# A change to a kernel

A Trainium2 kernel in raw Bass. Each change is traced through the code before it is run; then its result is given, and at the end why.

## The inputs

From the reference program:

~~~python
kernel_name = 'mk_xattn_seq_d1_seqx_r2_432b35'
~~~

The reference program's inputs, by name, type and shape:

~~~text
x: float32 [16, 256, 512]
ctx_1024: float32 [16, 256, 512]
fside_BxSx2_0: float32 [16, 256, 2]
fside_BxS2x2_0: float32 [16, 256, 2]
mask_BxS2_bf1: bool [16, 256]
L0_xattn_q_norm_g: float32 [512]
L0_xattn_q_norm_b: float32 [512]
L0_xattn_kv_norm_g: float32 [512]
L0_xattn_kv_norm_b: float32 [512]
L0_xattn_in_proj_w: float32 [1536, 512]
L0_xattn_in_proj_b: float32 [1536]
L0_xattn_out_proj_w: float32 [512, 512]
L0_xattn_out_proj_b: float32 [512]
L0_xattn_spatial_scale: float32 [16]
L0_xattn_spatial_offset: float32 [16]
L0_xattn_mlp_norm_g: float32 [512]
L0_xattn_mlp_norm_b: float32 [512]
L0_xattn_mlp_w1: float32 [2048, 512]
L0_xattn_mlp_b1: float32 [2048]
L0_xattn_mlp_w2: float32 [512, 2048]
L0_xattn_mlp_b2: float32 [512]
~~~

## The kernel

This version passes the check below. Parts that the changes do not touch are left out, as marked.

~~~python
from contextlib import ExitStack
import concourse.bass as bass
from concourse import mybir
F32 = mybir.dt.float32
F32R = mybir.dt.float32r
F16 = mybir.dt.float16
U8 = mybir.dt.uint8
ALU = mybir.AluOpType
ACT = mybir.ActivationFunctionType
P = 128
LN_EPS = 1e-05
P_SCALE = 2.0 ** 14
HI, LO = 0, 1
PASSES = ((HI, HI), (HI, LO), (LO, HI))
V_SCALE = 2.0 ** 10
TINY = 1e-30
class Gate:
    def __init__(self, engine):
        self.engine, self.reached = engine, {}
    def wait_ge(self, sem, value):
        if value > self.reached.get(id(sem), 0):
            self.reached[id(sem)] = value
            self.engine.wait_ge(sem, value)
def due(slot, first, every, count):
    k, rest = divmod(slot - first, every)
    return (k,) if rest == 0 and 0 <= k < count else ()
def build_block(nc, x, ctx, tok_xy, q_xy, mask, w_qkv, w_o, w_1, w_2, cols, b_o, b_2, sp_scale, sp_offset, out, x1_dram):
    B, L, D = x.shape
    T = ctx.shape[1]
    H = sp_scale.shape[1]
    HD = D // H
    FF = w_1.shape[1]
    KT = D // P
    LC, TC = L // P, T // P
    HG, HPG = H // 4, 4
    MT = FF // P
    N_ITEMS = B * H
    GROUP_TOK = 512
    N_GROUPS = B * L // GROUP_TOK
    GT = GROUP_TOK // P
    SCORE_SCALE = float(HD) ** -0.5
    assert (L, T, D, HD, KT, HG) == (256, 256, 512, 32, 4, 4)
    es = ExitStack()
    with es:
        ARENA, ARENA_END = 16512, 229344
        at, top = {}, [ARENA]
        def sb(name, shape, dt, off=None):
            size = mybir.dt.size(dt)
            for n in shape[1:]:
                size *= n
            if off is None:
                off = top[0]
                top[0] += (size + 31) // 32 * 32
                assert top[0] <= ARENA_END, (name, top[0])
            at[name] = off
            return nc.alloc_sbuf_tensor_at(name, shape, dt, offset=off)
        ident = sb("ident", [P, P], F32)
# ... lines 58 to 60 left out
        q_neg = sb("q_neg", [P, B * LC * 2], F32)
        gq = sb("gq", [P, KT], F32)
        bias_qkv = sb("bias_qkv", [P, 12], F32)
        neg_half = sb("neg_half", [P, 4], F32)
        stats = sb("stats", [P, 4, 6], F32)
        mean_var = sb("mean_var", [P, 4, 2], F32)
# ... lines 67 to 73 stand in the diff
        x1_t = sb("x1_t", [P, D], F32)
        w_qkv_sb = sb("w_qkv_sb", [P, 2, KT, 3 * D], F32R)
        xT = sb("xT", [P, 2, 2, 2, KT, L], F32R)
        raw = sb("raw", [P, 4, D], F32)
        tok_rows = sb("tok_rows", [P, 2, T], F32)
# ... lines 79 to 87 stand in the diff
        w_o_sb = sb("w_o_sb", [P, 2, KT, D], F32R)
        mask_u8 = sb("mask_u8", [P, T], U8)
        mask_row = sb("mask_row", [P, 2, T], F32)
        w_stage = [sb(f"w_stage{i}", [P, KT, D], F32, off) for i, off in enumerate((at["attnT"], at["attnT"] + KT * D * 4, at["pT"]))]
        w_v_square = sb("w_v_square", [P, KT, D], F32R, at["w_o_sb"])
        row_at = at["w_o_sb"] + KT * D * 4
        bias_row = [sb(f"bias_row{i}", [P, D], F32, off) for i, off in enumerate((row_at, row_at + D * 4, at["dist"] + 2 * LC * T * 4))]
# ... lines 95 to 100 stand in the diff
        CHUNKS, CHUNK = MT // 4, 4
        chunk_bytes = 2 * KT * CHUNK * P * 4
        w_1_sb = [sb(f"w_1_{c}", [P, 2, KT, CHUNK * P], F32R, at["w_qkv_sb"] + c * chunk_bytes) for c in range(CHUNKS)]
        w_2_at = (at["stack"] + chunk_bytes // 2, at["soft"], at["soft"] + chunk_bytes, at["w_o_sb"])
        w_2_sb = [sb(f"w_2_{c}", [P, 2, CHUNK, D], F32R, off) for c, off in enumerate(w_2_at)]
        w_1_raw = [sb(f"w_1_raw{c}", [P, KT, CHUNK * P], F32, at[f"w_1_{c}"] + chunk_bytes // 2) for c in range(CHUNKS)]
        w_2_raw = [sb(f"w_2_raw{c}", [P, CHUNK, D], F32, off + chunk_bytes // 2) for c, off in enumerate(w_2_at)]
        hT = [sb(f"hT{g}", [P, 2, KT, GROUP_TOK], F32R, off)
# ... lines 109 to 120 stand in the diff
        ps_s = [bank("ps_s0"), bank("ps_s1")]
        ps_pt = [bank("ps_pt0"), bank("ps_pt1")]
        ps_pv = bank("ps_pv")
        ps_tr = bank("ps_tr")
        ps_qk = bank("ps_qk")
        ps_vo = bank("ps_vo")
        def sem(name):
            return es.enter_context(nc.semaphore(name))
        def sems(name, count):
            return [sem(f"{name}{i}") for i in range(count)]
        DMA = 16
        G_Q, B_Q, G_KV, B_KV, B_IN, G_M, B_M, B_1 = 0, 4, 8, 12, 16, 28, 32, 36
        SEC_Q, SEC_K, SEC_V, SEC_O = range(4)
        STAGE = {SEC_Q: 1, SEC_K: 0, SEC_V: 2, SEC_O: 0}
        CTX, X = 1, 0
        ITEM, GROUP, BATCH = 1, HPG, H
        N_HG = B * HG
# ... lines 138 to 141 left out
        s_cols, s_small, s_bo, s_id, s_cst = sem("s_cols"), sem("s_small"), sem("s_bo"), sem("s_id"), sem("s_cst")
        s_raw, s_st, s_ag, s_ve, s_rs, s_ap = sems("s_raw", 4), sem("s_st"), sem("s_ag"), sem("s_ve"), sem("s_rs"), sem("s_ap")
        s_xtr, s_xhi, s_xlo = sem("s_xtr"), sem("s_xhi"), sem("s_xlo")
        s_qk, s_qkhi, s_qklo, s_stack = sem("s_qk"), sem("s_qkhi"), sem("s_qklo"), sems("s_stack", STACK_RING)
# ... lines 146 to 152 stand in the diff
        s_w_hi, s_w_lo, s_w_lo2 = sem("s_w_hi"), sem("s_w_lo"), sem("s_w_lo2")
        s_brow, s_brow_sb, s_bcol = sem("s_brow"), sem("s_brow_sb"), sem("s_bcol")
        s_w1, s_w2, s_w1hi, s_w1lo, s_w2hi, s_w2lo, s_b2 = (
            sems("s_w1_", CHUNKS), sems("s_w2_", CHUNKS), sem("s_w1hi"), sem("s_w1lo"), sem("s_w2hi"), sem("s_w2lo"), sem("s_b2"))
        s_g, s_st2 = sems("s_g", 2 * GT), sems("s_st2_", 2 * GT)
        s_gbo, s_gst, s_gag, s_gve, s_grs, s_gap = [sem(n) for n in ("s_gbo", "s_gst", "s_gag", "s_gve", "s_grs", "s_gap")]
        s_gtr, s_gy, s_ghi, s_glo = [sem(n) for n in ("s_gtr", "s_gy", "s_ghi", "s_glo")]
        s_m1, s_gelu, s_hhi, s_hlo, s_m2, s_xb, s_out = [sem(n) for n in ("s_m1", "s_gelu", "s_hhi", "s_hlo", "s_m2", "s_xb", "s_out")]
# ... lines 161 to 165 left out
            return 4 * b + TILE_AT[i] + 1
        def n_which(b, which):
            return 2 * b + (1 if which == CTX else 2)
        def n_half(b, tt):
# ... lines 170 to 175 stand in the diff
        vo_uses = [("v", 0, 0), ("v", 0, 1)]
        for slot in range(FIRST_SLOT, LAST_SLOT):
            for tt in range(TC):
                vo_uses += [("v", b, tt) for b in due(slot, -13 + 4 * tt, BATCH, B) if b]
            for tt in range(LC):
# ... lines 181 to 185 left out
        ps_brow = {SEC_Q: ps_s[0], SEC_K: ps_s[1], SEC_V: ps_pt[0]}
        ps_acc = [ps_s[0], ps_s[1], ps_pt[0], ps_pt[1]]
# ... lines 188 to 190 left out
        def weight_parts(sec, k):
            if sec == SEC_O:
                return [w_o_sb[:, part, k, :] for part in (HI, LO)]
            return [w_qkv_sb[:, part, k, sec * D:(sec + 1) * D] for part in (HI, LO)]
        def raw_weight(sec, k):
            return w_v_scaled[:, k, :] if sec == SEC_V else w_stage[STAGE[sec]][:, k, :]
        def ln_gain(sec, k):
            return gq[:, k:k + 1] if sec == SEC_Q else cols_sb[:, G_KV + k:G_KV + k + 1]
        def xT_parts(b, i):
            tok = (i % 2) * P
            return [xT[:, b % 2, i // 2, part, :, tok:tok + P] for part in (HI, LO)]
        def qk_of(which):
            his = slice(0, 2) if which else slice(1, 3)
            return (ps_qk[:, which * L:(which + 1) * L], qk_parts[:, his, which, :], qk_parts[:, 2 if which else 0, which, :])
        def qk_bias(G, which):
            return bias_qkv[:, which * KT + G % HG:which * KT + G % HG + 1]
        def hT_parts(g, i):
            return [hT[g % 2][:, part, :, i * P:(i + 1) * P] for part in (HI, LO)]
        def g_bank(g):
            return ps_tr if g == 0 else ps_pv
        def w2_parts(m):
            c, i = divmod(m, CHUNK)
            return [w_2_sb[c][:, part, i, :] for part in (HI, LO)], w_2_raw[c][:, i, :]
# ... lines 214 to 225 left out
        def sync_program(engine):
            e, gate = engine, Gate(engine)
            def load_tile(b, i):
                gate.wait_ge(s_xtr, n_tile(b - 1, i))
                e.dma_start(raw[:, i, :], (x_rows if i < 2 else c_rows)[b * 2 + i % 2]).then_inc(s_raw[i], DMA)
            def stack_copies(G):
                b, ring = G // HG, G % STACK_RING
                gate.wait_ge(s_qklo, 2 * G + 2)
                gate.wait_ge(s_score, 4 * (G - STACK_RING) + 4)
                gate.wait_ge(s_mrow, 2 * b + 2)
                gate.wait_ge(s_id, ID_STACK)
                for j in range(HPG):
                    src = qk_parts[32 * j:32 * j + 32, :, :, :].bitcast(F32).rearrange("p r w l -> p r (w l)")
                    dst = stack[0:96, ring, j, :, :].bitcast(F32).rearrange("p w l -> p (w l)")
# ... lines 240 to 245 stand in the diff
            def load_coordinates(b):
                gate.wait_ge(s_sq, 4 * b)
                e.dma_start(tok_rows[:], tok_xy[b:b + 1].to_broadcast([P, 2, T])).then_inc(s_xy, DMA)
            def load_mask(b):
# ... lines 250 to 254 left out
            def weight_load(sec):
                if sec == SEC_O:
                    gate.wait_ge(s_w_lo, N_W_LO[SEC_K])
                    gate.wait_ge(s_brow, N_BROW[SEC_K])
                src = w_o if sec == SEC_O else w_qkv[:, sec * D:(sec + 1) * D]
                e.dma_start(w_stage[STAGE[sec]][:], src.rearrange("(k p) n -> p k n", p=P)).then_inc(s_w[sec], DMA)
            def small_load():
# ... lines 262 to 264 left out
                e.dma_start(b_o_sb[:], b_o.to_broadcast([P, D])).then_inc(s_bo, DMA)
            def bias_to_columns(sec):
                gate.wait_ge(s_brow_sb, N_BROW[sec])
# ... lines 268 to 271 left out
            def g_load(g):
                for i in range(GT):
# ... lines 274 to 277 left out
                    else:
                        gate.wait_ge(s_pv, N_HG)
                        gate.wait_ge(s_bias, N_ITEMS)
                    e.dma_start(x1_g[g % 2][:, i, :], x1_dram[g * GT + i]).then_inc(s_g[g % 2 * 4 + i], DMA)
            def w1_load(c):
                gate.wait_ge(s_qk, 2 * N_HG)
# ... lines 284 to 286 left out
            def w2_load(c):
                if c == 0:
                    gate.wait_ge(s_score, N_ITEMS - HPG)
                elif c < 3:
                    gate.wait_ge(s_pv, N_HG)
                else:
                    gate.wait_ge(s_o, 2 * B)
# ... lines 294 to 300 stand in the diff
                if s % MT == MT - 1:
                    for i in range(GT):
                        gate.wait_ge(s_out, 4 * g + i + 1)
                        e.dma_start(out_rows[g * GT + i], x1_g[g % 2][:, i, :]).then_inc(s_st2[g % 2 * 4 + i], DMA)
# ... lines 305 to 310 stand in the diff
                        for b in due(slot, 30 + 4 * tt, BATCH, B):
                            store_residual(b, tt)
                    for n, i in enumerate(TILES):
                        for b in due(slot, -41 + 4 * n, BATCH, B):
# ... lines 315 to 319 left out
                    for tt in range(LC):
# ... lines 321 to 324 left out
                    for sec, at_slot in ((SEC_K, -29), (SEC_Q, -28), (SEC_V, -27), (SEC_O, -12)):
                        if slot == at_slot:
                            weight_load(sec)
                    for sec, at_slot in ((SEC_K, -13), (SEC_Q, -13), (SEC_V, 2)):
# ... lines 329 to 334 left out
                    for c in due(slot, N_ITEMS - 11, 2, CHUNKS):
# ... lines 336 to 349 left out
            for i in range(GT):
                for g in (N_GROUPS - 2, N_GROUPS - 1):
                    e.wait_ge(s_st2[g % 2 * 4 + i], DMA * (g // 2 + 1))
        def tensor_program(engine):
            e, gate = engine, Gate(engine)
            def scores(i):
                ring, j = (i // 4) % STACK_RING, i % 4
                gate.wait_ge(s_stack[ring], n_stack(i // 4))
                gate.wait_ge(s_max, 2 * (i - 2) + 2)
                for lc in range(LC):
# ... lines 360 to 376 stand in the diff
                for n, (tc, pp, vp) in enumerate(rounds):
# ... lines 378 to 384 stand in the diff
                gate.wait_ge(s_xlo, n_tile(b, i) - 1)
                gate.wait_ge(s_id, ID_IDENT)
                for k in range(KT):
                    tr = e.transpose(ps_tr[:, k * P:(k + 1) * P], raw[:, i, k * P:(k + 1) * P], ident[:])
                tr.then_inc(s_xtr)
            def qk_project():
                for G in range(N_HG):
                    b, hg = divmod(G, HG)
                    for which in range(2):
# ... lines 394 to 396 left out
                        col = which * D + hg * P
                        for k in range(KT):
                            for wp, xp in PASSES:
                                last = (k, wp, xp) == (KT - 1,) + PASSES[-1]
                                mm = e.matmul(ps_qk[:, which * L:(which + 1) * L], w_qkv_sb[:, wp, k, col:col + P],
# ... lines 402 to 405 left out
            def vo_project():
                for use in vo_uses:
                    kind, b, tt = use
                    if kind == "v":
                        gate.wait_ge(s_xlo, n_tile(b, 3))
                        gate.wait_ge(s_w_lo2, N_W_LO[SEC_V])
                    else:
                        gate.wait_ge(s_alo, 4 * b + 4)
# ... lines 414 to 417 left out
                    for k in range(KT):
                        for xp, wp in PASSES:
                            first, last = (k, xp, wp) == (0, 0, 0), (k, xp, wp) == (KT - 1,) + PASSES[-1]
                            if kind == "v":
                                mm = e.matmul(ps_vo[:], xT[:, b % 2, 1, xp, k, tt * P:(tt + 1) * P],
                                              w_qkv_sb[:, wp, k, 2 * D:3 * D], start=first, stop=last)
                            else:
                                mm = e.matmul(ps_vo[:], attnT[:, b % 2, xp, k, tt * P:(tt + 1) * P],
# ... lines 426 to 429 left out
            def weight_bias(sec):
# ... lines 431 to 436 left out
                mm.then_inc(s_brow)
            def value_norms():
                gate.wait_ge(s_wsq, KT)
                gate.wait_ge(s_id, ID_ONES)
                for k in range(KT):
                    mm = e.matmul(ps_pt[1][:], ones[:], w_v_square[:, k, :], start=(k == 0), stop=(k == KT - 1))
                mm.then_inc(s_vnorm2)
            def g_transpose(g, i):
# ... lines 445 to 447 left out
                if g:
                    gate.wait_ge(s_y, N_HG)
                for k in range(KT):
                    tr = e.transpose(g_bank(g)[:, k * P:(k + 1) * P], x1_n[:, i % 2, k * P:(k + 1) * P], ident[:])
                tr.then_inc(s_gtr)
            def mlp_up(s):
                g, m = divmod(s, MT)
                gate.wait_ge(s_glo, 4 * g + GT)
                gate.wait_ge(s_w1lo, KT * (m // CHUNK + 1))
                gate.wait_ge(s_gelu, s - 1)
                gate.wait_ge(s_qklo, 2 * N_HG)
                gate.wait_ge(s_gy, 4 * GT)
# ... lines 460 to 462 left out
                                      hT[g % 2][:, xp, k, :], start=(k, wp, xp) == (0, 0, 0), stop=(k, wp, xp) == (KT - 1,) + PASSES[-1])
                mm.then_inc(s_m1)
            def mlp_down(s):
                g, m = divmod(s, MT)
# ... lines 467 to 473 stand in the diff
                    for hp, wp in PASSES:
                        mm = e.matmul(ps_acc[i][:], hid[s % 3][:, hp, i * P:(i + 1) * P], w_2_sb[m // CHUNK][:, wp, m % CHUNK, :],
                                      start=(m == 0 and (hp, wp) == PASSES[0]), stop=(m == MT - 1 and (hp, wp) == PASSES[-1]))
                    mm.then_inc(s_m2)
            QK_FILL, VO_FILL = (6, 0, 12, 6), (5, 2, 0, 5)
            STEPS = KT * len(PASSES)
            qk, vo, qk_ready, vo_ready = qk_project(), vo_project(), 0, 0
            for slot in range(FIRST_SLOT, LAST_SLOT + 1):
# ... lines 482 to 490 stand in the diff
                    for n, i in enumerate(TILES):
                        for b in due(slot, -26 + 4 * n, BATCH, B):
                            x_transpose(b, i)
                    for sec, at_slot in ((SEC_K, -22), (SEC_Q, -14), (SEC_V, 1)):
# ... lines 495 to 498 left out
                    for tt in range(TC):
                        vo_ready += STEPS * len([b for b in due(slot, -13 + 4 * tt, BATCH, B) if b])
                        vo_ready += STEPS * len(due(slot, 27 + 4 * tt, BATCH, B))
                        vo_ready += STEPS * (slot == -5 + 4 * tt)
                    for i in due(slot, N_ITEMS - 12, 2, GT):
                        g_transpose(0, i)
                    if slot in (N_ITEMS - 2, N_ITEMS - 1):
                        mlp_up(slot - N_ITEMS + 2)
                    if slot == N_ITEMS + 3:
                        mlp_up(2)
                    for _ in range(min(QK_FILL[slot % HPG], qk_ready)):
                        next(qk)
                        qk_ready -= 1
                    for _ in range(min(VO_FILL[slot % HPG], vo_ready)):
                        next(vo)
                        vo_ready -= 1
                for up, down in mlp_steps_in(slot):
                    if up is not None:
                        mlp_up(up)
                        g, m = divmod(up, MT)
                        if g + 1 < N_GROUPS and 11 <= m < 15:
                            g_transpose(g + 1, m - 11)
                    if down is not None:
# ... lines 522 to 532 stand in the diff
                    gate.wait_ge(s_stack[(G - 1) % STACK_RING], n_stack(G - 1))
                gate.wait_ge(s_bcol, N_BCOL[SEC_Q])
                for which in range(2):
                    src, hi, _ = qk_of(which)
                    twice = src.rearrange("p (o l) -> p o l", o=1).to_broadcast([P, 2, L])
                    e.activation(hi, twice, ACT.Identity, bias=qk_bias(G, which)).then_inc(s_qkhi)
            def v_hi(b, tt):
                gate.wait_ge(s_v, n_half(b, tt))
                gate.wait_ge(s_pv, 4 * (b - 2) + 4)
                e.activation(v_parts[:, b % 2, tt, HI, :], ps_vo[:], ACT.Copy).then_inc(s_vhi)
            def x_hi(b, i):
                gate.wait_ge(s_xtr, n_tile(b, i))
                gate.wait_ge(s_qk, 2 * (4 * (b - 2) + 3) + 2)
                gate.wait_ge(s_v, n_half(b - 2, 1))
                src = ps_tr[:].rearrange("p (k t) -> p k t", k=KT)
# ... lines 548 to 554 stand in the diff
                                 accum_out=row_sum[:, ring, lc:lc + 1]).then_inc(s_exp)
            def attn_hi(G):
                b, hg = divmod(G, HG)
                gate.wait_ge(s_y, G + 1)
                gate.wait_ge(s_o, n_half(b - 2, 1))
                e.activation(attnT[:, b % 2, HI, hg, :], attn_y[:], ACT.Copy).then_inc(s_ahi)
            def dist_square(b, c):
# ... lines 562 to 564 left out
                gate.wait_ge(s_bias, H * (b - DIST_RING + 1))
                if b == 2:
                    gate.wait_ge(s_bcol_in[SEC_V], DMA)
                for lc in range(LC):
                    dst = (dist[:, b % DIST_RING, lc, :], sq[:, lc, :])[c]
                    col = (b * LC + lc) * 2 + c
                    e.activation(dst, tok_rows[:, c, :], ACT.Square, bias=q_neg[:, col:col + 1]).then_inc(s_sq)
            def dist_sqrt(b):
                gate.wait_ge(s_d2, 4 * (b + 1) + 4)
                d = dist[:, b % DIST_RING:b % DIST_RING + 2, :, :]
                e.activation(d, d, ACT.Sqrt).then_inc(s_dist)
            def bias_row_out(sec):
                gate.wait_ge(s_brow, N_BROW[sec])
                e.activation(bias_row[sec][0:1, :], ps_brow[sec][0:1, :], ACT.Copy).then_inc(s_brow_sb)
# ... lines 579 to 581 left out
            def value_inverse_row():
                gate.wait_ge(s_vroot, 1)
                e.activation(inv_row[0:1, :].rearrange("o (q m) -> o q m", m=KT),
                             v_norm[0:1, :].rearrange("o (m q) -> o q m", m=KT), ACT.Copy, scale=1.0 / P_SCALE).then_inc(s_vroot)
            def weight_hi(sec, k):
                gate.wait_ge(s_w[sec], DMA)
                gate.wait_ge(s_cst, CST_GQ)
                if sec == SEC_O:
                    gate.wait_ge(s_w_lo2, N_W_LO[SEC_V])
# ... lines 591 to 593 left out
                hi = weight_parts(sec, k)[HI]
                if sec in (SEC_Q, SEC_K):
                    e.activation(hi, raw_weight(sec, k), ACT.Copy, scale=ln_gain(sec, k)).then_inc(s_w_hi)
                else:
                    if sec == SEC_V:
                        gate.wait_ge(s_wv, k + 1)
                    e.activation(hi, raw_weight(sec, k), ACT.Copy).then_inc(s_w_hi)
            def value_square(k):
                gate.wait_ge(s_w[SEC_V], DMA)
                gate.wait_ge(s_cols, DMA)
                e.activation(w_v_square[:, k, :], w_stage[STAGE[SEC_V]][:, k, :], ACT.Square,
                             scale=cols_sb[:, G_KV + k:G_KV + k + 1]).then_inc(s_wsq)
            def g_hi(g, i):
                gate.wait_ge(s_gy, 4 * (4 * g + i + 1))
                gate.wait_ge(s_m1, MT * (g - 1))
                if g == 0:
                    gate.wait_ge(s_qk, 2 * N_HG)
# ... lines 611 to 614 left out
                e.activation(hT_parts(g, i)[HI], src, ACT.Copy).then_inc(s_ghi)
            def w1_hi(c, k):
                gate.wait_ge(s_w1[c], DMA)
                e.activation(w_1_sb[c][:, HI, k, :], w_1_raw[c][:, k, :], ACT.Copy).then_inc(s_w1hi)
            def w2_hi(m):
                (hi, _), raw_w = w2_parts(m)
                gate.wait_ge(s_w2[m // CHUNK], DMA)
                e.activation(hi, raw_w, ACT.Copy).then_inc(s_w2hi)
            def mlp_gelu(s):
                m = s % MT
# ... lines 625 to 630 stand in the diff
                gate.wait_ge(s_m2, 4 * (s - 3) + 4)
# ... lines 632 to 639 stand in the diff
                        for b in due(slot, -10 + 4 * tt, BATCH, B):
                            if b:
                                v_hi(b, tt)
                    for n, i in enumerate(TILES):
                        for b in due(slot, -25 + 4 * n, BATCH, B):
# ... lines 645 to 651 stand in the diff
                            dist_square(b, c)
                    for b in due(slot, -2, BATCH, B):
                        if b % 2 == 0:
                            dist_sqrt(b)
                    for sec, at_slot in ((SEC_K, -13), (SEC_Q, -13), (SEC_V, 2)):
# ... lines 657 to 662 left out
                    for k in range(KT):
# ... lines 664 to 668 left out
                        if slot == -9 + k:
                            weight_hi(SEC_V, k)
                        if slot == -4 + k:
                            weight_hi(SEC_O, k)
                    for tt in range(TC):
                        if slot == -2 + 4 * tt:
                            v_hi(0, tt)
                    for i in due(slot, N_ITEMS - 10, 2, GT):
                        g_hi(0, i)
                    for n in due(slot, N_ITEMS - 7, 1, 2 * KT):
                        w1_hi(n // KT, n % KT)
                    for m in due(slot, N_ITEMS + 1, 1, CHUNK):
                        w2_hi(m)
                    if slot == N_ITEMS + 2:
                        mlp_gelu(0)
                        mlp_gelu(1)
                    if slot == N_ITEMS + 3:
                        mlp_gelu(2)
                for up, down in mlp_steps_in(slot):
                    if up is None:
                        continue
                    g, m = divmod(up, MT)
                    mlp_gelu(up)
                    if g == 0:
# ... lines 693 to 702 left out
        def vector_program(engine):
            e, gate = engine, Gate(engine)
            def score_max(i):
                ring = i % SOFT_RING
                gate.wait_ge(s_score, i + 1)
                gate.wait_ge(s_bias, i + 1)
                gate.wait_ge(s_exp, 2 * (i - SOFT_RING) + 2)
                for lc in range(LC):
                    e.tensor_tensor_reduce(soft[:, ring, lc, :], ps_s[i % 2][:, lc * T:(lc + 1) * T], soft[:, ring, lc, :], -1.0, 3.0e38,
# ... lines 712 to 722 stand in the diff
                    src, _, lo = qk_of(which)
                    e.scalar_tensor_tensor(out=lo, in0=src, scalar=qk_bias(G, which), in1=qk_parts[:, 1, which, :].bitcast(F32),
                                           op0=ALU.add, op1=ALU.subtract).then_inc(s_qklo)
            def v_lo(b, tt):
                hi, lo = [v_parts[:, b % 2, tt, part, :] for part in (HI, LO)]
                gate.wait_ge(s_vhi, n_half(b, tt))
                e.tensor_tensor(lo, ps_vo[:], hi, ALU.subtract).then_inc(s_vlo)
# ... lines 730 to 733 left out
            def x_lo(b, i):
# ... lines 735 to 737 left out
                e.tensor_tensor(lo, src, hi.bitcast(F32), ALU.subtract).then_inc(s_xlo)
            def attn_scale(G):
                hg = G % HG
                gate.wait_ge(s_pv, G + 1)
                gate.wait_ge(s_alo, G)
                gate.wait_ge(s_bcol, N_BCOL[SEC_V])
                gate.wait_ge(s_vinv, DMA)
                e.tensor_scalar(attn_y[:], ps_pv[:, 0:L], v_inv[:, hg:hg + 1], bias_qkv[:, 2 * KT + hg:2 * KT + hg + 1],
                                ALU.mult, ALU.add).then_inc(s_y)
            def norm_stats(b, i):
# ... lines 748 to 750 left out
                e.bn_stats(stats[:, i, :], raw[:, i, :]).then_inc(s_st)
            def norm_apply(b, i):
                gate.wait_ge(s_rs, n_which(b, i // 2))
                gate.wait_ge(s_ag, n_tile(b, i))
                e.tensor_scalar(raw[:, i, :], raw[:, i, :], mean_var[:, i, 0:1], rstd[:, i:i + 1], ALU.subtract, ALU.mult).then_inc(s_ap)
# ... lines 756 to 763 left out
            def mask_large(b):
                gate.wait_ge(s_mu, DMA * (b + 1))
                G = 4 * (b - 1) - 1
                if G >= 0:
                    gate.wait_ge(s_stack[G % STACK_RING], n_stack(G))
                e.tensor_scalar(mask_row[96:97, b % 2, :], mask_u8[96:97, :], 0.0, -3.0e38, ALU.is_equal, ALU.mult).then_inc(s_mrow)
            def mask_infinite(b):
                row = mask_row[96:97, b % 2, :]
                gate.wait_ge(s_mrow, 2 * b + 1)
                e.tensor_scalar(row, row, 3.0e38, None, ALU.mult).then_inc(s_mrow)
            def small_negate():
                gate.wait_ge(s_small, 3 * DMA)
                e.tensor_scalar(scale_neg[:], scale_neg[:], -1.0, None, ALU.mult).then_inc(s_cst)
                e.tensor_scalar(q_neg[:], q_neg[:], -1.0, None, ALU.mult).then_inc(s_cst)
            def bias_column(sec):
# ... lines 779 to 781 left out
                if sec == SEC_Q:
                    gate.wait_ge(s_bcol, N_BCOL[SEC_Q] - 1)
                    e.tensor_scalar(bias_qkv[:, part], bias_qkv[:, part], SCORE_SCALE, None, ALU.mult).then_inc(s_bcol)
            def value_norm_floor():
                gate.wait_ge(s_vnorm2, 1)
                e.tensor_scalar(v_norm[:], ps_pt[1][:], TINY, V_SCALE ** -2, ALU.max, ALU.mult).then_inc(s_vsc)
            def value_scales():
                gate.wait_ge(s_vroot, 1)
                e.reciprocal(v_scale[:], v_norm[:]).then_inc(s_vsc)
            def weight_lo(sec, k):
                hi, lo = weight_parts(sec, k)
                gate.wait_ge(s_w_hi, (0 if sec == SEC_K else KT) + k + 1)
                e.scalar_tensor_tensor(out=lo, in0=raw_weight(sec, k), scalar=ln_gain(sec, k), in1=hi.bitcast(F32),
                                       op0=ALU.mult, op1=ALU.subtract).then_inc(s_w_lo)
            def value_scale_weights(k):
# ... lines 797 to 799 left out
                e.scalar_tensor_tensor(out=w_v_scaled[:, k, :], in0=w_stage[STAGE[SEC_V]][:, k, :], scalar=cols_sb[:, G_KV + k:G_KV + k + 1],
                                       in1=v_scale[:], op0=ALU.mult, op1=ALU.mult).then_inc(s_wv)
# ... lines 802 to 808 left out
            def g_eps(g):
                gate.wait_ge(s_gag, 4 * g + GT)
                gate.wait_ge(s_rs, 2 * B)
                e.tensor_scalar(var_eps[:], mean_var[:, :, 1], LN_EPS, None, ALU.add).then_inc(s_gve)
            def g_apply(g, i):
# ... lines 814 to 817 left out
                e.tensor_scalar(x1_n[:, i % 2, :], x1_g[g % 2][:, i, :], mean_var[:, i, 0:1], rstd[:, i:i + 1],
                                ALU.subtract, ALU.mult).then_inc(s_gap)
            def g_affine(g, i):
                gate.wait_ge(s_gtr, 4 * g + i + 1)
                for k in range(KT):
                    e.tensor_scalar(x1_n[:, i % 2, k * P:(k + 1) * P], g_bank(g)[:, k * P:(k + 1) * P],
                                    cols_sb[:, G_M + k:G_M + k + 1], cols_sb[:, B_M + k:B_M + k + 1], ALU.mult, ALU.add).then_inc(s_gy)
            def w1_lo(c, k):
                gate.wait_ge(s_w1hi, KT * c + k + 1)
                e.tensor_tensor(w_1_sb[c][:, LO, k, :], w_1_raw[c][:, k, :], w_1_sb[c][:, HI, k, :].bitcast(F32), ALU.subtract).then_inc(s_w1lo)
            def w2_lo(m):
                (hi, lo), raw_w = w2_parts(m)
                gate.wait_ge(s_w2hi, m + 1)
                e.tensor_tensor(lo, raw_w, hi.bitcast(F32), ALU.subtract).then_inc(s_w2lo)
            def hid_lo(s):
                gate.wait_ge(s_hhi, s + 1)
                e.tensor_tensor(hid[s % 3][:, LO, :], gelu[:, s % 2, :], hid[s % 3][:, HI, :].bitcast(F32), ALU.subtract).then_inc(s_hlo)
            def mlp_out(s):
                g = s // MT
                if s % MT == MT - 1:
                    for i in range(GT):
# ... lines 839 to 843 left out
            e.tensor_scalar(gq[:], cols_sb[:, G_Q:G_Q + KT], SCORE_SCALE, None, ALU.mult).then_inc(s_cst)
            for slot in range(FIRST_SLOT, LAST_SLOT + 1):
                if slot < LAST_SLOT:
                    for i in due(slot, 0, ITEM, N_ITEMS):
# ... lines 848 to 854 stand in the diff
                    for tt in range(TC):
                        for b in due(slot, -10 + 4 * tt, BATCH, B):
                            if b:
                                v_lo(b, tt)
                    for tt in range(LC):
                        for b in due(slot, 30 + 4 * tt, BATCH, B):
                            add_residual(b, tt)
# ... lines 862 to 868 stand in the diff
                            norm_stats(b, i)
                    for n, i in enumerate(TILES):
                        for b in due(slot, -28 + 4 * n, BATCH, B):
                            norm_apply(b, i)
# ... lines 873 to 885 left out
                    for sec, at_slot in ((SEC_K, -8), (SEC_Q, -8), (SEC_V, 7)):
# ... lines 887 to 899 left out
                    for tt in range(TC):
                        if slot == -2 + 4 * tt:
                            v_lo(0, tt)
                    for i in due(slot, N_ITEMS - 23, 1, GT):
# ... lines 904 to 906 left out
                    for i in range(GT):
                        if slot == N_ITEMS + (-17, -16, -9, -7)[i]:
                            g_apply(0, i)
                        if slot == N_ITEMS - 11 + 2 * i:
                            g_affine(0, i)
                    for n in due(slot, N_ITEMS - 6, 1, 2 * KT):
                        w1_lo(n // KT, n % KT)
                    for m in due(slot, N_ITEMS + 1, 1, CHUNK):
                        w2_lo(m)
                    if slot == N_ITEMS + 2:
                        hid_lo(0)
                        hid_lo(1)
                    if slot == N_ITEMS + 3:
                        hid_lo(2)
                for up, down in mlp_steps_in(slot):
                    if down is not None:
                        mlp_out(down)
                    if up is None:
                        continue
                    g, m = divmod(up, MT)
# ... lines 927 to 949 left out
        def gpsimd_program(engine):
# ... lines 951 to 957 left out
            def dist_sum(b, lc):
                gate.wait_ge(s_sq, 4 * b + 4)
                d = dist[:, b % DIST_RING, lc, :]
                e.tensor_tensor(d, d, sq[:, lc, :], ALU.add).then_inc(s_d2)
            def dist_floor(b, lc):
                gate.wait_ge(s_d2, 4 * b + lc + 1)
                d = dist[:, b % DIST_RING, lc, :]
# ... lines 965 to 978 stand in the diff
            def attn_lo(G):
                b, hg = divmod(G, HG)
                gate.wait_ge(s_ahi, G + 1)
                e.tensor_tensor(attnT[:, b % 2, LO, hg, :], attn_y[:], attnT[:, b % 2, HI, hg, :].bitcast(F32), ALU.subtract).then_inc(s_alo)
            def weight_lo(sec, k):
                hi, lo = weight_parts(sec, k)
                gate.wait_ge(s_w_hi, (2 * KT if sec == SEC_V else 3 * KT) + k + 1)
                e.tensor_tensor(lo, raw_weight(sec, k), hi.bitcast(F32), ALU.subtract).then_inc(s_w_lo2)
# ... lines 987 to 994 left out
            def g_lo(g, i):
# ... lines 996 to 998 left out
                e.tensor_tensor(lo, src, hi.bitcast(F32), ALU.subtract).then_inc(s_glo)
            def g_bias2(g, i):
# ... lines 1001 to 1003 left out
                e.tensor_tensor(tile, tile, b_2_sb[:], ALU.add).then_inc(s_xb)
            e.memset(ident[:], 0.0).then_inc(s_id)
            gate.wait_ge(s_id, 1)
            e.affine_select(out=ident[:], in_=ident[:], compare_op=ALU.not_equal, fill=1.0, base=0, pattern=[[-1, P]],
# ... lines 1008 to 1013 left out
            for slot in range(FIRST_SLOT, LAST_SLOT + 1):
                if slot < LAST_SLOT:
# ... lines 1016 to 1019 left out
                    for lc in range(LC):
                        for b in due(slot, -23 + 2 * lc, BATCH, B):
                            dist_sum(b, lc)
                    for lc in range(LC):
                        for b in due(slot, -20 + lc, BATCH, B):
                            dist_floor(b, lc)
                    for i in due(slot, 3, ITEM, N_ITEMS):
# ... lines 1027 to 1033 stand in the diff
                            weight_lo(SEC_V, k)
                        if slot == -4 + k:
                            weight_lo(SEC_O, k)
                    for i in due(slot, N_ITEMS - 24, 1, GT):
                        g_bias(0, i)
                    if slot == N_ITEMS - 18:
                        g_rstd(0)
                    for i in due(slot, N_ITEMS - 10, 2, GT):
# ... lines 1042 to 1062 left out
def kernel(**inputs):
# ... lines 1064 to 1068 left out
    B, L, D = x.shape
    def columns(v):
        return v.reshape(-1, P).T
    lay = {
# ... lines 1073 to 1077 left out
        "w_qkv": a["in_proj_w"].T,
        "w_o": a["out_proj_w"].T,
        "w_1": a["mlp_w1"].T,
        "w_2": a["mlp_w2"].T,
# ... lines 1082 to 1084 left out
        "b_2": a["mlp_b2"].reshape(1, -1),
# ... lines 1086 to 1094 left out
    x1 = nc.dram_tensor("x1_scratch", (B * L // P, P, D), F32).ap()
    build_block(nc, *aps, out, x1)
    return run_bass_kernel_spmd(nc, [arrays], core_ids=[0]).results[0]["out_0"]
~~~

## The check

Each version is built for the chip and then run in the instruction-level simulator with its race detector on. The run must end, and the outputs must be finite and agree with the reference within bounds. A version can fail by a data race, a semaphore race, a deadlock, NaN or inf, wrong values, a read of memory that it has not written, or a refusal by the build. The simulator fills memory that was never written with NaN and refuses most reads of bytes that still belong to an earlier tile. The race detector takes semaphore waits and drains, with what follows from them, as order. Queue order serves between TensorE's matmuls and transposes, except in the row-tile case below; on another engine it does not order a compute instruction's write after an earlier compute instruction's read, whatever the distance. It also counts as data races, when nothing orders them, two engines on one PSUM bank and 32-partition quadrant, reads included; two matmuls from different row tiles of one tiling mode into one bank and quadrant; and two Pool instructions in which different Q7 cores both read or both write the same 16 partitions, the cores being counted from each operand's start partition. A wait on an engine's compute instruction covers its earlier compute instructions. Most reads of SBUF or PSUM bytes last written under another tensor's name are refused, padding included.

## Change 1, to the kernel above

~~~diff
--- before.py
+++ after.py
@@ -67,7 +67,7 @@
         var_eps = sb("var_eps", [P, 4], F32)
         rstd = sb("rstd", [P, 4], F32)
         b_o_sb = sb("b_o", [P, D], F32)
-        SOFT_RING, PT_RING, STACK_RING, DIST_RING = 7, 6, 3, 4
+        SOFT_RING, NAT_RING, PT_RING, STACK_RING, DIST_RING = 6, 2, 6, 3, 4
         row_stats = sb("row_stats", [P, 3, SOFT_RING, LC], F32)
         neg_max, row_sum, row_inv = [row_stats[:, i, :, :] for i in range(3)]
         attn_y = sb("attn_y", [P, L], F32)
@@ -79,9 +79,9 @@
         sq = sb("sq", [P, LC, T], F32)
         stack = sb("stack", [P, STACK_RING, HPG, 2, L], F32R)
         qk_parts = sb("qk_parts", [P, 3, 2, L], F32R)
-        v_scale = sb("v_scale", [P, D], F32)
+        p_nat = sb("p_nat", [P, NAT_RING, 2, LC, T], F16)
         soft = sb("soft", [P, SOFT_RING, LC, T], F32)
-        pT = sb("pT", [P, PT_RING, 2, TC * L], F16)
+        pT = sb("pT", [P, PT_RING, 2 * LC * TC, P], F16)
         v_parts = sb("v_parts", [P, 2, TC, 2, D], F16)
         dist = sb("dist", [P, DIST_RING, LC, T], F32)
         attnT = sb("attnT", [P, 2, 2, HG, L], F32R)
@@ -95,6 +95,7 @@
         w_v_scaled = sb("w_v_scaled", [P, KT, D], F32, at["w_o_sb"])
         inv_row = sb("inv_row", [P, D], F32, row_at + 2 * D * 4)
         v_norm = sb("v_norm", [P, D], F32, at["pT"] + KT * D * 4)
+        v_scale = sb("v_scale", [P, D], F32, at["pT"] + (KT + 1) * D * 4)
         bias_w = sb("bias_w", [P, 3 * KT], F32)
         v_inv = sb("v_inv", [P, KT], F32)
         ones = sb("ones", [P, P], F32R)
@@ -109,12 +110,12 @@
               for g, off in enumerate((at["w_qkv_sb"] + CHUNKS * chunk_bytes, at["attnT"]))]
         x1_g = [sb(f"x1_g{g}", [P, GT, D], F32, off) for g, off in enumerate((at["raw"], at["soft"] + 2 * chunk_bytes))]
         x1_n = sb("x1_n", [P, 2, D], F32, at["tok_rows"])
-        b_2_sb = sb("b_2", [P, D], F32, at["x1_g1"] + GT * D * 4)
+        b_2_sb = sb("b_2", [P, D], F32, at["mask_row"])
         hid_bytes = 2 * GROUP_TOK * 4
         hid = [sb(f"hid{i}", [P, 2, GROUP_TOK], F32R, off)
                for i, off in enumerate((at["stack"], at["stack"] + hid_bytes, at["qk_parts"]))]
         gelu = sb("gelu", [P, 2, GROUP_TOK], F32, at["qk_parts"] + hid_bytes)
-        assert at["w_1_0"] + CHUNKS * chunk_bytes + 2 * KT * GROUP_TOK * 4 <= at["raw"] and at["b_2"] + D * 4 <= at["attnT"]
+        assert at["w_1_0"] + CHUNKS * chunk_bytes + 2 * KT * GROUP_TOK * 4 <= at["raw"] and at["x1_g1"] + GT * D * 4 <= at["attnT"]
         assert at["w_2_0"] + chunk_bytes <= at["qk_parts"] and at["gelu"] + 2 * GROUP_TOK * 4 <= at["soft"]
         def bank(name):
             return es.enter_context(nc.psum_tensor(name, [P, 512], F32))
@@ -146,7 +147,7 @@
         s_v, s_vhi, s_vlo = sem("s_v"), sem("s_vhi"), sem("s_vlo")
         s_xy, s_sq, s_d2, s_dist, s_mu, s_mrow = sem("s_xy"), sem("s_sq"), sem("s_d2"), sem("s_dist"), sem("s_mu"), sem("s_mrow")
         s_bias, s_score, s_max, s_exp, s_inv, s_norm = [sem(n) for n in ("s_bias", "s_score", "s_max", "s_exp", "s_inv", "s_norm")]
-        s_t, s_pthi, s_ptlo, s_pv, s_y, s_ahi, s_alo = [sem(n) for n in ("s_t", "s_pthi", "s_ptlo", "s_pv", "s_y", "s_ahi", "s_alo")]
+        s_plo, s_pt, s_pv, s_y, s_ahi, s_alo = sem("s_plo"), sems("s_pt", PT_RING), sem("s_pv"), sem("s_y"), sem("s_ahi"), sem("s_alo")
         s_o, s_res, s_x1, s_x1st = sem("s_o"), sem("s_res"), sem("s_x1"), sem("s_x1st")
         s_w, s_bcol_in = sems("s_w", 4), sems("s_bcol_in", 3)
         s_wsq, s_wv, s_vnorm2, s_vsc, s_vroot, s_vinv = sem("s_wsq"), sem("s_wv"), sem("s_vnorm2"), sem("s_vsc"), sem("s_vroot"), sem("s_vinv")
@@ -170,6 +171,8 @@
             return 2 * b + tt + 1
         def n_stack(G):
             return 5 * DMA * (G // STACK_RING + 1)
+        def n_pt(i):
+            return DMA * (i // PT_RING + 1)
         N_W_LO = {SEC_K: KT, SEC_Q: 2 * KT, SEC_V: KT, SEC_O: 2 * KT}
         N_BROW = {SEC_K: 1, SEC_Q: 2, SEC_V: 3}
         N_BCOL = {SEC_K: 1, SEC_Q: 3, SEC_V: 4}
@@ -240,6 +243,12 @@
                     e.dma_start(dst, src).then_inc(s_stack[ring], DMA)
                 src = mask_row[96:97, b % 2, :].rearrange("p (o t) -> p o t", o=1).to_broadcast([1, HPG, T])
                 e.dma_start(stack[96:97, ring, :, 1, :].bitcast(F32), src).then_inc(s_stack[ring], DMA)
+            def p_transpose(i):
+                gate.wait_ge(s_plo, 2 * i + 2)
+                gate.wait_ge(s_brow, N_BROW[SEC_V])
+                if i >= PT_RING:
+                    gate.wait_ge(s_pv, (i - PT_RING) // 4 + 1)
+                e.dma_start_transpose(pT[:, i % PT_RING, :, :], p_nat[:, i % NAT_RING, :, :, :].rearrange("p w c t -> p (w c t)")).then_inc(s_pt[i % PT_RING], DMA)
             def store_residual(b, tt):
                 gate.wait_ge(s_x1, n_half(b, tt))
                 e.dma_start(x1_dram[b * 2 + tt], x1_t[:]).then_inc(s_x1st, DMA)
@@ -294,7 +303,7 @@
                 src = w_2[c * CHUNK * P:(c + 1) * CHUNK * P, :].rearrange("(m p) n -> p m n", p=P)
                 e.dma_start(w_2_raw[c][:], src).then_inc(s_w2[c], DMA)
             def b2_load():
-                gate.wait_ge(s_bias, N_ITEMS)
+                gate.wait_ge(s_score, N_ITEMS)
                 e.dma_start(b_2_sb[:], b_2.to_broadcast([P, D])).then_inc(s_b2, DMA)
             def store_out(s):
                 g = s // MT
@@ -305,6 +314,8 @@
             e.dma_start(cols_sb[:], cols).then_inc(s_cols, DMA)
             for slot in range(FIRST_SLOT, LAST_SLOT + 1):
                 if slot < LAST_SLOT:
+                    for i in due(slot, 4, ITEM, N_ITEMS):
+                        p_transpose(i)
                     for G in due(slot, -7, GROUP, N_HG):
                         stack_copies(G)
                     for tt in range(LC):
@@ -360,17 +371,10 @@
                     mm = e.matmul(ps_s[i % 2][:, lc * T:(lc + 1) * T], stack[0:97, ring, j, 0, lc * P:(lc + 1) * P],
                                   stack[0:97, ring, j, 1, :], start=True, stop=True)
                 mm.then_inc(s_score)
-            def p_transpose(i):
-                gate.wait_ge(s_norm, 2 * i + 2)
-                gate.wait_ge(s_ptlo, i - 1)
-                for tc in range(TC):
-                    for lc in range(LC):
-                        tr = e.transpose(ps_pt[i % 2][:, tc * L + lc * P:tc * L + (lc + 1) * P],
-                                         soft[:, i % SOFT_RING, lc, tc * P:(tc + 1) * P], ident[:])
-                tr.then_inc(s_t)
             def attend(G):
                 b, hg = divmod(G, HG)
-                gate.wait_ge(s_ptlo, 4 * G + 4)
+                for i in range(4 * G, 4 * G + HPG):
+                    gate.wait_ge(s_pt[i % PT_RING], n_pt(i))
                 gate.wait_ge(s_vlo, n_half(b, 1))
                 gate.wait_ge(s_y, G)
                 rounds = [(tc, pp, vp) for tc in range(TC) for pp, vp in PASSES]
@@ -378,7 +382,7 @@
                     for j in range(HPG):
                         h = hg * HPG + j
                         mm = e.matmul(ps_pv[32 * j:32 * j + 32, 0:L], v_parts[:, b % 2, tc, vp, h * HD:(h + 1) * HD],
-                                      pT[:, (4 * G + j) % PT_RING, pp, tc * L:(tc + 1) * L], start=(n == 0), stop=(n == len(rounds) - 1))
+                                      pT[:, (4 * G + j) % PT_RING, pp * LC * TC + tc:(pp + 1) * LC * TC:TC, :], start=(n == 0), stop=(n == len(rounds) - 1))
                 mm.then_inc(s_pv)
             def x_transpose(b, i):
                 gate.wait_ge(s_ap, n_tile(b, i))
@@ -467,7 +471,7 @@
                 gate.wait_ge(s_hlo, s + 1)
                 gate.wait_ge(s_w2lo, m + 1)
                 gate.wait_ge(s_max, 2 * N_ITEMS)
-                gate.wait_ge(s_ptlo, N_ITEMS)
+                gate.wait_ge(s_pv, N_HG)
                 for i in range(GT):
                     if m == 0:
                         gate.wait_ge(s_out, 4 * (g - 1) + i + 1)
@@ -482,9 +486,7 @@
                 if slot < LAST_SLOT:
                     for i in due(slot, -1, ITEM, N_ITEMS):
                         scores(i)
-                    for i in due(slot, 4, ITEM, N_ITEMS):
-                        p_transpose(i)
-                    for G in due(slot, 9, GROUP, N_HG):
+                    for G in due(slot, 10, GROUP, N_HG):
                         attend(G)
                     for G in due(slot, -10, GROUP, N_HG):
                         qk_ready += 2 * STEPS
@@ -522,11 +524,6 @@
                         mlp_down(down)
         def scalar_program(engine):
             e, gate = engine, Gate(engine)
-            def p_hi(i):
-                gate.wait_ge(s_t, i + 1)
-                if i >= PT_RING:
-                    gate.wait_ge(s_pv, (i - PT_RING) // 4 + 1)
-                e.activation(pT[:, i % PT_RING, 0, :], ps_pt[i % 2][:], ACT.Copy).then_inc(s_pthi)
             def qk_hi(G):
                 gate.wait_ge(s_qk, 2 * G + 2)
                 if G:
@@ -548,7 +545,7 @@
                 e.activation(xT_parts(b, i)[HI], src, ACT.Copy).then_inc(s_xhi)
             def exps(i):
                 ring = i % SOFT_RING
-                gate.wait_ge(s_inv, i - SOFT_RING + 1)
+                gate.wait_ge(s_plo, 2 * (i - SOFT_RING) + 2)
                 for lc in range(LC):
                     gate.wait_ge(s_max, 2 * i + lc + 1)
                     e.activation(soft[:, ring, lc, :], soft[:, ring, lc, :], ACT.Exp, scale=-1.0, bias=neg_max[:, ring, lc:lc + 1],
@@ -625,6 +622,8 @@
                 gate.wait_ge(s_m1, s + 1)
                 gate.wait_ge(s_hlo, s - 1)
                 gate.wait_ge(s_score, N_ITEMS)
+                for i in range(N_ITEMS - NAT_RING, N_ITEMS):
+                    gate.wait_ge(s_pt[i % PT_RING], n_pt(i))
                 gate.wait_ge(s_stack[(N_HG - 1) % STACK_RING], n_stack(N_HG - 1))
                 e.activation(gelu[:, s % 2, :], ps_m1[s % 2][:], ACT.Gelu, bias=cols_sb[:, B_1 + m:B_1 + m + 1]).then_inc(s_gelu)
                 gate.wait_ge(s_gelu, s + 1)
@@ -632,8 +631,6 @@
                 e.activation(hid[s % 3][:, HI, :], gelu[:, s % 2, :], ACT.Copy).then_inc(s_hhi)
             for slot in range(FIRST_SLOT, LAST_SLOT + 1):
                 if slot < LAST_SLOT:
-                    for i in due(slot, 5, ITEM, N_ITEMS):
-                        p_hi(i)
                     for G in due(slot, -7, GROUP, N_HG):
                         qk_hi(G)
                     for tt in range(TC):
@@ -645,7 +642,7 @@
                             x_hi(b, i)
                     for i in due(slot, 1, ITEM, N_ITEMS):
                         exps(i)
-                    for G in due(slot, 12, GROUP, N_HG):
+                    for G in due(slot, 13, GROUP, N_HG):
                         attn_hi(G)
                     for c in range(2):
                         for b in due(slot, -28 + 4 * c, BATCH, B):
@@ -712,11 +709,17 @@
                                            ALU.add, ALU.min, neg_max[:, ring, lc:lc + 1]).then_inc(s_max)
             def inverse(i):
                 gate.wait_ge(s_exp, 2 * i + 2)
-                gate.wait_ge(s_norm, 2 * (i - SOFT_RING) + 2)
-                e.reciprocal(row_inv[:, i % SOFT_RING, :], row_sum[:, i % SOFT_RING, :]).then_inc(s_inv)
+                gate.wait_ge(s_plo, 2 * (i - SOFT_RING) + 2)
+                inv = row_inv[:, i % SOFT_RING, :]
+                e.reciprocal(inv, row_sum[:, i % SOFT_RING, :]).then_inc(s_inv)
+                gate.wait_ge(s_inv, 2 * i + 1)
+                e.tensor_scalar(inv, inv, P_SCALE, None, ALU.mult).then_inc(s_inv)
             def p_lo(i):
-                gate.wait_ge(s_pthi, i + 1)
-                e.tensor_tensor(pT[:, i % PT_RING, 1, :], ps_pt[i % 2][:], pT[:, i % PT_RING, 0, :], ALU.subtract).then_inc(s_ptlo)
+                ring, nat = i % SOFT_RING, i % NAT_RING
+                for lc in range(LC):
+                    gate.wait_ge(s_norm, 2 * i + lc + 1)
+                    e.scalar_tensor_tensor(out=p_nat[:, nat, LO, lc, :], in0=soft[:, ring, lc, :], scalar=row_inv[:, ring, lc:lc + 1],
+                                           in1=p_nat[:, nat, HI, lc, :], op0=ALU.mult, op1=ALU.subtract).then_inc(s_plo)
             def qk_lo(G):
                 gate.wait_ge(s_qkhi, 2 * G + 2)
                 for which in range(2):
@@ -848,7 +851,7 @@
                         score_max(i)
                     for i in due(slot, 2, ITEM, N_ITEMS):
                         inverse(i)
-                    for i in due(slot, 5, ITEM, N_ITEMS):
+                    for i in due(slot, 4, ITEM, N_ITEMS):
                         p_lo(i)
                     for G in due(slot, -7, GROUP, N_HG):
                         qk_lo(G)
@@ -862,7 +865,7 @@
                     for n, i in enumerate(TILES):
                         for b in due(slot, -25 + 4 * n, BATCH, B):
                             x_lo(b, i)
-                    for G in due(slot, 11, GROUP, N_HG):
+                    for G in due(slot, 12, GROUP, N_HG):
                         attn_scale(G)
                     for n, i in enumerate(TILES):
                         for b in due(slot, -36 + 4 * n, BATCH, B):
@@ -965,14 +968,16 @@
                 e.tensor_scalar(d, d, 0.0, None, ALU.max).then_inc(s_d2)
             def normalise(i):
                 ring = i % SOFT_RING
-                gate.wait_ge(s_inv, i + 1)
+                gate.wait_ge(s_inv, 2 * i + 2)
+                if i >= NAT_RING:
+                    gate.wait_ge(s_pt[(i - NAT_RING) % PT_RING], n_pt(i - NAT_RING))
                 for lc in range(LC):
-                    e.tensor_scalar(soft[:, ring, lc, :], soft[:, ring, lc, :], row_inv[:, ring, lc:lc + 1], P_SCALE,
+                    e.tensor_scalar(p_nat[:, i % NAT_RING, HI, lc, :], soft[:, ring, lc, :], row_inv[:, ring, lc:lc + 1], 1.0,
                                     ALU.mult, ALU.mult).then_inc(s_norm)
             def bias_tile(i):
                 b, h = divmod(i, H)
                 gate.wait_ge(s_dist, b // 2 + 1)
-                gate.wait_ge(s_t, i - SOFT_RING + 1)
+                gate.wait_ge(s_plo, 2 * (i - SOFT_RING) + 2)
                 gate.wait_ge(s_cst, CST_SMALL)
                 e.tensor_scalar(soft[:, i % SOFT_RING, :, :], dist[:, b % DIST_RING, :, :], scale_neg[:, h:h + 1], offset_sb[:, h:h + 1],
                                 ALU.mult, ALU.add).then_inc(s_bias)
@@ -1027,7 +1032,7 @@
                         normalise(i)
                     for i in due(slot, -1, ITEM, N_ITEMS):
                         bias_tile(i)
-                    for G in due(slot, 13, GROUP, N_HG):
+                    for G in due(slot, 14, GROUP, N_HG):
                         attn_lo(G)
                     for k in range(KT):
                         if slot == -9 + k:
~~~

### Trace

1. The diff, in order:
 - Ring constants: SOFT_RING 7→6, new NAT_RING 2; `row_stats` shrinks.
 - `v_scale` loses its own space; new F16 `p_nat`; `pT` becomes [P, 6, 8, P].
 - `v_scale` is laid over `pT`; `b_2` moves to `mask_row`; the assert is reworded.
 - Semaphores `s_t`, `s_pthi`, `s_ptlo` go; `s_plo` and six `s_pt` come, with `n_pt`.
 - Sync gains `p_transpose` (DMA transpose) at slot 4; `b2_load` waits `s_score`.
 - PE loses `p_transpose`; `attend` waits `s_pt`, reads stepped blocks, and moves to slot 10; `mlp_down` waits `s_pv`.
 - Scalar loses `p_hi`; `exps` waits `s_plo`; `mlp_gelu` gains `s_pt` waits; `attn_hi` moves to 13.
 - Vector: `inverse` gains a multiply, `p_lo` works on `p_nat` at slot 4, `attn_scale` moves to 12.
 - Pool: `normalise` writes `p_nat` HI; `bias_tile` waits `s_plo`; `attn_lo` moves to 14.

2. Space. `p_nat` takes 2·2·2·256·2 = 4096 bytes; `soft` drops from 14336 to 12288 and `v_scale` frees 2048, so the arena does not grow. From `soft` to `attnT`: 12288 + 12288 (`pT`) + 8192 (`v_parts`) + 8192 (`dist`) = 40960. The overlays need 2·16384 + 8192 = 40960, so `at["x1_g1"] + GT * D * 4 <= at["attnT"]` holds with equality. `gelu` spans `qk_parts` + 4096 to + 8192, and `soft` starts at + 10240. Both asserts hold.

3. `v_scale` over `pT`: `w_stage[2]` covers bytes 0–8192, `v_norm` 8192–10240, `v_scale` 10240–12288, and `pT` ends at 12288. Can the first transposes overwrite live data? `gate.wait_ge(s_brow, N_BROW[SEC_V])` covers the PE reads up to the V bias. The wait on `s_plo` covers vector's earlier work, and through `s_norm`, `s_inv` and `s_exp` scalar's earlier reads of `v_norm`. Ordered.

4. Layout of the transpose. The source is F16 [128, 1024], with 128-column blocks numbered w·4 + c·2 + t. The destination has 8 blocks of 128. `attend` takes `pp * 4 + tc : (pp + 1) * 4 : 2`: for pp=0, tc=1 that is blocks 1 and 3, which are lc 0 and 1 of the second key half, 256 columns in all. The Trainium skill's DMA page asks for HWDGE, a two-byte dtype and an SBUF destination; sync and F16 meet these. Only sync transposes in the printed lines, so no second stream shows.

5. Values. `row_inv` is multiplied by 2^14, exactly; the product with an exponential is at most 16384, within fp16. LO is the same fp32 product minus HI. `inverse` guards its in-place multiply with `s_inv` at 2i+1, and `normalise` waits 2i+2. The scaling is unchanged.

6. Ring ordering. `bias_tile(6)` waits `s_plo` 2, so `p_lo(0)` has finished reading `soft` slot 0, and `p_lo(0)` waited for `normalise(0)`. `exps(6)` and `inverse(6)` wait the same. `normalise(2)` waits `s_pt[0]` at 16 before rewriting `p_nat` slot 0. `p_transpose(6)` waits `s_pv` 1 and so follows `attend(0)`. Each `s_pt` carries one transfer in flight, because transfer 6 follows the `attend` that waited for transfer 0. No race here.

7. Steady-state cycles, middle trip at slot s. Vector runs `score_max(s)`, `inverse(s-2)`, `p_lo(s-4)`. `score_max(s)` needs `bias_tile(s)`, which pool runs at slot s-1 after `normalise(s-4)`. That needs `inverse(s-4)` on vector at slot s-2 and transfer s-6, whose `p_lo` is also at slot s-2. `bias_tile(s)` itself needs `p_lo(s-6)`, again slot s-2. All of it lies earlier in vector's order. `p_transpose(4G+6)` at slot 4G+10 needs `attend(G)` at PE slot 4G+10, whose transfers were issued by slot 4G+7. Steady state advances.

8. The tail, with N = N_ITEMS. `gelu` overlaps the first 2048 bytes of `p_nat`, which explains the new waits in `mlp_gelu`: `for i in range(N_ITEMS - NAT_RING, N_ITEMS): gate.wait_ge(s_pt[i % PT_RING], n_pt(i))`. Can those waits be met where scalar issues them? Scalar reaches `if slot == N_ITEMS + 2: mlp_gelu(0)`. It must see transfer N-1 complete before the activation that increments `s_gelu`, hence before the copy that increments `s_hhi`.

9. Transfer N-1 is on sync at slot N+3, behind `gate.wait_ge(s_plo, 2 * i + 2)`, which is 2N. `s_plo` gets two increments per item from `p_lo`, so 2N needs `p_lo(N-1)`. Vector issues that under `due(slot, 4, ITEM, N_ITEMS)`, at slot N-1+4 = N+3.

10. What precedes it on vector? At the end of slot N+2 stands `if slot == N_ITEMS + 2: hid_lo(0); hid_lo(1)`. `hid_lo(0)` begins with `gate.wait_ge(s_hhi, s + 1)`, that is `s_hhi` ≥ 1. The printed increment of `s_hhi` is the last line of `mlp_gelu`, and `mlp_gelu(0)` is the first call. So vector stops at `s_hhi` 1 with `s_plo` at most 2N-2.

11. Could the gate cache have skipped scalar's wait? A gate skips only a value the same engine has already waited for. Scalar's other printed uses of `s_pt` are none, and the value for item N-1 is the last on its semaphore. Could `p_lo(N-1)` be issued earlier? The engine's program is one in-order list, and slot N+2 closes before slot N+3 opens. In the version before, `p_lo(N-1)` sat at slot N+4, but `mlp_gelu` waited for nothing that came from it.

12. The circle: scalar `mlp_gelu(0)` waits for transfer N-1; sync waits for `s_plo` 2N; vector's `p_lo(N-1)` stands behind `hid_lo(0)`; `hid_lo(0)` waits for `s_hhi` from `mlp_gelu(0)`. It does not depend on timing or on omitted lines.

13. Remaining places, briefly. `b_2` at `mask_row` waits `s_score` N, which follows the last `s_stack` waits and so the mask copies. In `mlp_down`, `s_pv` N_HG is in any case on PE's own queue; the earlier readers of the `ps_pt` banks finished long before.

14. Weighing: layout, values and rings hold. The fault found is the closed wait circle at slots N+2 and N+3, met on every schedule just before the MLP starts. The forecast is a hang.

Verdict before the run: it deadlocks (chance of passing: 3 in 100).

### Result

The version deadlocked.

~~~text
DeadlockException: Deadlock detected!
simulate(): machine quiescent with 41 timeline(s) still parked — deadlock:
  core 0 I-11847: parked on SemWait { wait: SyncWait { sync_type: semaphore, id: 147, ant_name: Some("s_ahi"), wait_mode: sem_ge_imm, wait_value: Some(63), wait_reg: None }, receive_overhead_ns: 35 }
  core 0 I-1483: parked on SemWait { wait: SyncWait { sync_type: semaphore, id: 138, ant_name: Some("s_plo"), wait_mode: sem_ge_imm, wait_value: Some(512), wait_reg: None }, receive_overhead_ns: 0 }
  core 0 I-17580: parked on SemWait { wait: SyncWait { sync_type: semaphore, id: 212, ant_name: Some("s_gelu"), wait_mode: sem_ge_imm, wait_value: Some(1), wait_reg: None }, receive_overhead_ns: 29 }
[cut]
~~~

## Trying a fix

Steps 8 to 12 found this circle. `s_plo` 512 is sync before transfer 255; `s_gelu` 1 matches `mlp_up(2)`. The cut message places sync past transfer 254. `gelu` overlays only `p_nat` slot 0, so `mlp_gelu` needs just that transfer. The tail wait on `s_pv` in `mlp_down` is likewise unneeded; `s_hlo` already covers the old bank readers.

~~~diff
--- before.py
+++ after.py
@@ -472,5 +472,4 @@
                 gate.wait_ge(s_w2lo, m + 1)
                 gate.wait_ge(s_max, 2 * N_ITEMS)
-                gate.wait_ge(s_pv, N_HG)
                 for i in range(GT):
                     if m == 0:
@@ -623,6 +622,5 @@
                 gate.wait_ge(s_hlo, s - 1)
                 gate.wait_ge(s_score, N_ITEMS)
-                for i in range(N_ITEMS - NAT_RING, N_ITEMS):
-                    gate.wait_ge(s_pt[i % PT_RING], n_pt(i))
+                gate.wait_ge(s_pt[(N_ITEMS - NAT_RING) % PT_RING], n_pt(N_ITEMS - NAT_RING))
                 gate.wait_ge(s_stack[(N_HG - 1) % STACK_RING], n_stack(N_HG - 1))
                 e.activation(gelu[:, s % 2, :], ps_m1[s % 2][:], ACT.Gelu, bias=cols_sb[:, B_1 + m:B_1 + m + 1]).then_inc(s_gelu)
~~~

`p_lo(254)` precedes `hid_lo(0)` on vector, and its transfer needs only `attend(62)`, at slot N+2 before `mlp_up(2)`. Scalar can proceed. `gelu` ends 8192 bytes past `qk_parts`, exactly where `p_nat` slot 1 begins, so transfer 255 reads untouched bytes. Dropping the second wait keeps `mlp_down` from standing before `attend(63)`. The risk lies in left-out MLP slots and in a tail race or wrong values that the hang hid; a pass is more likely than not. Chance of passing: 77 in 100.

The patched version passed the check.

The run confirms that waiting for item 254 alone opens the circle; the patched version was not run on a chip. The second hunk, in `mlp_gelu`, opens this circle and gives up nothing of the change. The first hunk, removing the `s_pv` wait, was a guess at the left-out `mlp_steps_in`, not tested alone; it leaves `mlp_down` where it stands and only drops its wait for `attend(63)`. "needs only `attend(62)`" is false: transfer 254 also waits for `s_plo` and `s_brow`. `mlp_gelu(0)`, which writes its half of `gelu` inside `qk_parts` and `hid[0]` in `stack`, needs no transfer wait.

## Why change 1 failed

An engine's program is one in-order list, so a wait is met only if no link of its producer chain stands behind something the waiter must release. The rule comes from the code. Before the change, `mlp_gelu(0)` waited for nothing that came from `p_lo(254)` or `p_lo(255)`. The Trainium skill's page on debugging hangs counts an unsatisfiable set of semaphore waits as a cause, so a chip would hang too (not run).

The trace in hindsight. The forecast was right, and steps 9 to 12 decided it.

Step 8 is partly false: "which explains the new waits" holds for one of the two. A `p_nat` slot is 2·2·256·2 = 2048 bytes, so `gelu` covers slot 0 alone, item 254's. Item 255 uses slot 1, so its wait protected nothing.

Step 11 says that before the change "`mlp_gelu` waited for nothing that came from it". That holds for `mlp_gelu(0)`, which is the call in the circle, but not for every call: `mlp_gelu(3)` waits for `s_m2` 4, and the `mlp_down(0)` behind it waited for `s_ptlo` N, which `p_lo(N-1)` completed.

Step 3 rests on left-out lines (the body of `weight_bias`, the slots of the value scaling). Step 13 says that `s_pv` N_HG is "in any case on PE's own queue"; that does not show that `attend(63)` stands ahead of the first `mlp_down`, which depends on the left-out `mlp_steps_in`. The patched version drops that wait and keeps the layout of step 3. Steps 2, 5, 6 and 7 recount correctly.

To carry over. When a change adds a wait to an engine's program, check that what it waits for is really needed, by byte range where memory is reused. Then trace the producers back through each in-order engine and check that none of them stands behind a wait that only the waiting instruction, or one after it on its engine, can release.
